# A change to a kernel

A Trainium2 kernel in raw Bass. Each change is traced through the code before it is run; then its result is given, and at the end why.

## The inputs

From the reference program:

~~~python
kernel_name = 'mk_decoder_preln_d1_seqx_r4_97a4d4'
~~~

The reference program's inputs, by name, type and shape:

~~~text
x: float32 [1, 2048, 256]
ctx_768: float32 [1, 1601, 192]
L0_attn_wavelengths: float32 [128]
L0_attn_phase_bias: float32 [128]
L0_attn_Wq: float32 [128, 256]
L0_attn_bq: float32 [128]
L0_attn_Wk: float32 [128, 256]
L0_attn_bk: float32 [128]
L0_attn_Wv: float32 [128, 256]
L0_attn_bv: float32 [128]
L0_attn_Wo: float32 [256, 128]
L0_attn_bo: float32 [256]
L0_xattn_Wq: float32 [256, 256]
L0_xattn_bq: float32 [256]
L0_xattn_Wk: float32 [192, 256]
L0_xattn_bk: float32 [256]
L0_xattn_Wv: float32 [192, 256]
L0_xattn_bv: float32 [256]
L0_xattn_W1: float32 [256, 512]
L0_xattn_b1: float32 [512]
L0_xattn_W2: float32 [512, 256]
L0_xattn_b2: float32 [256]
L0_ffn_W1: float32 [8, 256, 1024]
L0_ffn_b1: float32 [8, 1024]
L0_ffn_W2: float32 [8, 1024, 256]
L0_ffn_b2: float32 [8, 256]
L0_ffn_Wr: float32 [256, 8]
L0_ffn_br: float32 [8]
~~~

## The kernel

This version passes the check below. Parts that the changes do not touch are left out, as marked.

~~~python
from contextlib import ExitStack
import math
import concourse.bass as bass
from concourse import mybir
F32 = mybir.dt.float32
BF16 = mybir.dt.bfloat16
F16 = mybir.dt.float16
I32 = mybir.dt.int32
U32 = mybir.dt.uint32
ALU = mybir.AluOpType
ACT = mybir.ActivationFunctionType
AX = mybir.AxisListType
ds = bass.ds
P = 128
T = 2048
D = 256
KD = D // P
NT = T // P
QC = 512
NQ = T // QC
TPC = QC // P
HD = 128
S_PAIRS = NT // 2
M = 1601
YD = 192
YC = YD // 2
NH = 16
DH = D // NH
G = 4
NG = NH // G
MT = -(-M // P)
# ... lines 32 to 35 left out
E = 8
F = 1024
# ... lines 38 to 53 left out
class Chain:
    def __init__(self, eng, sem):
        self.eng, self.sem, self.base, self.n = eng, sem, 0, 0
    def inc(self, ins):
        self.n += 1
        ins.then_inc(self.sem, 1)
    def wait(self):
        self.eng.wait_ge(self.sem, self.base + self.n)
    def link(self, ins):
        self.inc(ins)
        self.wait()
# ... lines 65 to 71 left out
def layer(nc, a, out):
    ctx = ExitStack()
    with ctx:
        def sb(name, shape, dt=F32):
            return ctx.enter_context(nc.sbuf_tensor(name, shape, dt))
        def sem(name):
            return ctx.enter_context(nc.semaphore(name))
        k_parts = nc.dram_tensor("k_parts", [3, D, M], BF16, kind="Internal").ap()
        q_parts = nc.dram_tensor("q_parts", [3, D, T], BF16, kind="Internal").ap()
        x_rows = nc.dram_tensor("x_rows", [T, 2 * D], F32, kind="Internal").ap()
        out_rows = out.rearrange("b t n -> (b t) n")
        res = sb("res", [P, NT, D])
        w1e = sb("w1e", [P, KD * E * F])
        arena = sb("arena", [P, 16384])
        duo = sb("duo", [P, 4096 + 2048])
        pbuf = sb("pbuf", [P, 4, 1024])
        vbuf = sb("vbuf", [P, 3584])
        ident = sb("ident", [P, P])
        ones = sb("ones", [P, P])
        tri = sb("tri", [P, P])
        cols = sb("cols", [P, 13])
        rows = sb("rows", [P, 2 * D + E])
# ... lines 94 to 111 left out
        yT = w1e[0:YC, 0:2 * M].rearrange("p (c m) -> p c m", c=2)
        wk_x = w1e[0:YC, 3328:3840].rearrange("p (c n) -> p c n", c=2)
        wv_x = w1e[0:YC, 3840:4352].rearrange("p (c n) -> p c n", c=2)
        wqkv = w1e[:, 4352:5120].rearrange("p (w c n) -> p w c n", w=3, c=KD)
        bo_b = w1e[:, 9984:10240]
        wq_x = w1e[:, 15360:15872].rearrange("p (c n) -> p c n", c=KD)
        wo_s = w1e[:, 15872:16128]
        k_bf = w1e[:, 5120:5120 + 4864].bitcast(BF16)[:, 0:3 * KD * M].rearrange("p (j c m) -> p j c m", j=3, c=KD)
# ... lines 120 to 122 left out
        xT = [duo[:, 4096 + 1024 * b:5120 + 1024 * b].rearrange("p (k t) -> p k t", k=KD) for b in range(2)]
        sc_hi = [arena[:, 4096 * w:4096 * w + 2048].bitcast(F16).rearrange("p (c t) -> p c t", c=2) for w in range(2)]
        sc_lo = [arena[:, 4096 * w + 2048:4096 * w + 4096].bitcast(BF16).rearrange("p (c t) -> p c t", c=2) for w in range(2)]
        v_s = arena[:, 8192:10240].rearrange("p (t n) -> p t n", t=NT)
        aT = arena[:, 10240:10752]
        o_raw = arena[:, 10752:11264]
        th, tn = ([arena[:, c:c + 1024].rearrange("p (w n) -> p w n", w=2) for c in places] for places in ((11264, 14336), (12288, 10240)))
        acc0 = w1e[:, 12420:13444]
# ... lines 131 to 136 stand in the diff
        xn2 = arena[:, 13312:14336].rearrange("p (t n) -> p t n", t=TPC)
        qf = arena[:, 14336:15360].rearrange("p (c n) -> p c n", c=KD)
        w2_x = arena[:, 15360:16384].rearrange("p (f n) -> p f n", f=NF1)
        q_bf = w1e[:, 13824:13824 + 1536].bitcast(BF16).rearrange("p (j c n) -> p j c n", j=3, c=KD)
        def stack(base, width):
            return base[0:RS].bitcast(BF16).rearrange("p (h n) -> p h n", h=G)[:, :, 0:width]
        qst = [stack(w1e[:, 8324:12420], T), stack(arena[:, 4096:8192], T), stack(arena[:, 0:4096], T), stack(arena[:, 4096:8192], T)]
        kst = [stack(w1e[:, 5120:8322], M), stack(arena[:, 11396:14598], M), stack(arena[:, 8192:11394], M), stack(arena[:, 11396:14598], M)]
        gp = pbuf[:, :, :].rearrange("p a n -> p (a n)")[:, 0:M]
        gpT = pbuf[:, 2:4, :].rearrange("p a n -> p (a n)")[:, 0:MT * P].rearrange("p (t n) -> p t n", n=P)
# ... lines 147 to 153 stand in the diff
        xn = pbuf[:, :, :].rearrange("p a (t n) -> p (a t) n", n=D)
        hT = [pbuf[:, 2 + b, :].rearrange("p (f n) -> p f n", f=NF) for b in range(2)]
        vx = vbuf[:, 0:MT * NH * VW].rearrange("p (t n) -> p t n", t=MT)
        h_x = vbuf[:, 0:NF1 * QC].rearrange("p (f n) -> p f n", f=NF1)
        xn3T = vbuf[:, 2048:3072].rearrange("p (k n) -> p k n", k=KD)
        xgT = [vbuf[:, 2560 + 256 * b:2816 + 256 * b].rearrange("p (k n) -> p k n", k=KD) for b in range(2)]
        flat = res[:, :, :].rearrange("p t n -> p (t n)")
        b2e = flat[:, 0:E * D]
        xg = [flat[:, 2048 + 512 * b:2560 + 512 * b] for b in range(2)]
        rs = [flat[:, 3072 + D * b:3072 + D * b + D] for b in range(2)]
        ys = [flat[:, 3584 + D * b:3584 + D * b + D] for b in range(2)]
# ... lines 165 to 186 left out
        after = lambda i, n: duo[:, 4096 + 24 * i:4096 + 24 * i + n]
# ... lines 188 to 194 left out
        psum = ctx.enter_context(nc.psum_tensor("psum", [P, 8, 512], F32))
        ld_y = sem("ld_y"); ld_small = sem("ld_small"); ld_x = [sem(f"ld_x{q}") for q in range(NQ)]
        ld_ws = sem("ld_ws"); ld_wqkv = sem("ld_wqkv"); ld_w1e = sem("ld_w1e"); ld_w2e = sem("ld_w2e"); ld_b2e = sem("ld_b2e")
        consts = sem("consts"); late_consts = sem("late_consts")
        dve_own = sem("dve_own"); pool_own = sem("pool_own"); act_own = sem("act_own")
        k_proj = sem("k_proj"); k_evac = sem("k_evac"); k_split = sem("k_split"); k_stored = sem("k_stored")
        v_proj = sem("v_proj"); v_evac = sem("v_evac"); o_clear = sem("o_clear")
        col_ok = sem("col_ok"); xn_ok = sem("xn_ok"); norm_ok = sem("norm_ok"); xn_T = sem("xn_T"); xT_ok = sem("xT_ok")
# ... lines 203 to 210 stand in the diff
        bad_ok = sem("bad_ok"); bad_mm = sem("bad_mm"); flag_ok = sem("flag_ok")
        m_ld = sem("m_ld"); m_mm = sem("m_mm"); m_max = sem("m_max"); m_exp = sem("m_exp"); m_tr = sem("m_tr")
        m_pT = sem("m_pT"); m_pv = sem("m_pv"); m_out = sem("m_out"); m_red = sem("m_red")
        b2_added = sem("b2_added")
        f_tr = sem("f_tr"); f_xT = sem("f_xT"); f_h = sem("f_h"); f_relu = sem("f_relu"); f_y = sem("f_y"); f_res = sem("f_res")
        xn3_ok = sem("xn3_ok"); r_tr = sem("r_tr"); r_xT = sem("r_xT"); r_lg = sem("r_lg")
        r_sub = sem("r_sub"); r_exp = sem("r_exp"); r_one = sem("r_one"); r_rank = sem("r_rank"); r_used = sem("r_used"); r_blk = sem("r_blk")
        r_to = sem("r_to"); r_table = sem("r_table"); r_slots = sem("r_slots"); row_st = [sem(f"row_st{q}") for q in range(NQ)]
        g_ld = [sem(f"g_ld{b}") for b in range(2)]; g_tr = sem("g_tr"); g_xT = sem("g_xT"); g_h = sem("g_h")
        g_w = sem("g_w"); g_b1 = sem("g_b1"); g_act = sem("g_act"); g_y = sem("g_y"); g_ys = sem("g_ys")
# ... lines 221 to 230 stand in the diff
        XBQ, XBK, XB1 = 5, 7, 9
        b2_b, bv_b, br_b = rows[:, 0:D], rows[:, D:2 * D], rows[:, 2 * D:]
        def k_stack(eng, g, r):
            return eng.dma_start(kst[g][r * DH:(r + 1) * DH, :, :],
                                 k_parts[PARTS_K[r], g * G * DH:(g + 1) * G * DH, :].rearrange("(h d) m -> d h m", d=DH))
        @block.sync
        def _(sp):
            xv = a["x"].rearrange("b (t p) n -> p (b t) n", p=P)
            for q in range(NQ):
                sp.dma_start(res[:, q * TPC:(q + 1) * TPC, :], xv[:, q * TPC:(q + 1) * TPC, :]).then_inc(ld_x[q], 16)
                if q == 0:
                    sp.dma_start(wqkv, a["wqkv"].rearrange("w (c p) n -> p w c n", c=KD)).then_inc(ld_wqkv, 16)
            def q_stack(g, r, c0, cn, signal):
                sp.dma_start(qst[g][r * DH:(r + 1) * DH, :, c0:c0 + cn],
                             q_parts[PARTS_Q[r], g * G * DH:(g + 1) * G * DH, c0:c0 + cn].rearrange("(h d) t -> d h t", d=DH)
                             ).then_inc(signal, 16)
            for u in range(NQ):
                sp.wait_ge(q_split, u + 1)
                for j in range(3):
                    sp.dma_start(q_parts[j, :, u * QC:u * QC + QC].rearrange("(c p) t -> p c t", c=KD),
                                 q_bf[:, j]).then_inc(q_stored, 16)
                sp.wait_ge(q_stored, 48 * (u + 2))
                if u:
                    sp.wait_ge(st_q0, 96 * u)
                else:
                    sp.wait_ge(k_stored, 48)
                for r in range(6):
                    q_stack(0, r, u * QC, QC, st_q0)
            for g in range(1, NG):
                if g == 1:
                    sp.wait_ge(q_mm, 2 * NQ)
                    sp.wait_ge(q_split, NQ)
                if g == 3:
                    sp.wait_ge(c_mm, 2 * MT * NQ * 2)
                for r in range(6):
                    k_stack(sp, g, r).then_inc(st_ld[g], 16)
# ... lines 267 to 273 stand in the diff
            sp.wait_ge(flag_ok, 1)
            with sp.If(sp.value_load(again[0:1, 0:1], min_val=0, max_val=P) > 0):
                with sp.Fori(0, NH) as h:
                    sp.wait_ge(m_out, NT * h + 1)
                    for r in range(6):
                        sp.dma_start(gk[r * DH:(r + 1) * DH, :], k_parts[PARTS_K[r], ds(h * DH, DH), :]).then_inc(m_ld, 16)
                        sp.dma_start(gq[r * DH:(r + 1) * DH, :], q_parts[PARTS_Q[r], ds(h * DH, DH), :]).then_inc(m_ld, 16)
                sp.wait_ge(m_pv, NT * NH)
            sp.wait_ge(c_mm, 2 * MT * NQ * NG)
            sp.wait_ge(c_tr, NQ * NG)
            def w2(e):
                sp.dma_start(w2e[:, e, :].rearrange("p (f n) -> p f n", f=NF),
                             a["w2"][e].rearrange("(f p) n -> p f n", f=NF)).then_inc(ld_w2e, 16)
            def tokens(q):
                rows_v = x_rows.rearrange("(t p) n -> p t n", p=P)
                tiles = slice(q * TPC, (q + 1) * TPC)
                sp.wait_ge(xn3_ok, q + 1)
                sp.dma_start(rows_v[:, tiles, 0:D], xn[:, tiles, :]).then_inc(row_st[q], 16)
                sp.dma_start(rows_v[:, tiles, D:2 * D], res[:, tiles, :]).then_inc(row_st[q], 16)
# ... lines 293 to 297 left out
            sp.wait_ge(f_y, 2 * NQ)
            w2(E - 1)
            for q in range(NQ):
                sp.wait_ge(row_st[q], 32)
            sp.dma_start(b2e, a["b2"].partition_broadcast(P)).then_inc(ld_b2e, 16)
            sp.wait_ge(ld_b2e, 16)
        @block.gpsimd
        def _(pool):
# ... lines 306 to 308 left out
            ch.inc(pool.memset(ident[:, :], 0.0))
            ch.inc(pool.memset(tri[:, :], 1.0))
            ch.wait()
            pool.affine_select(out=ident[:, :], in_=ident[:, :], compare_op=ALU.not_equal, fill=1.0, base=0,
# ... lines 313 to 315 left out
            def low_parts(q):
                for w in range(2):
                    for c, src in ((1, th[q % 2]), (0, tn[q % 2])):
                        pool.wait_ge(sc_ok, 4 * q + 2 * w + 2 - c)
                        pool.tensor_tensor(sc_lo[w][:, c, q * QC:q * QC + QC], src[:, w], sc_hi[w][:, c, q * QC:q * QC + QC],
                                           ALU.subtract).then_inc(lo_ok, 1)
            def add_bo(q):
                pool.wait_ge(xn_ok, q + 1)
                r = res[:, q * TPC:(q + 1) * TPC, :]
                pool.tensor_tensor(r, r, bo_b.unsqueeze(1).to_broadcast([P, TPC, D]), ALU.add).then_inc(bo_added, 1)
            low_parts(0)
            pool.wait_ge(norm_ok, 1)
            for t in range(2 * TPC, NT):
                ins = pool.tensor_scalar(xn1[:, t, :], res[:, t, :], mv_late[:, t - 2 * TPC, 0:1], rstd_late[:, t - 2 * TPC:t - 2 * TPC + 1],
                                         ALU.subtract, ALU.mult)
# ... lines 331 to 346 left out
            ch.link(pool.tensor_tensor(kf, kf, k_bf[:, 0], ALU.subtract))
            ch.link(pool.tensor_copy(k_bf[:, 1], kf))
            ch.link(pool.tensor_tensor(kf, kf, k_bf[:, 1], ALU.subtract))
            pool.tensor_copy(k_bf[:, 2], kf).then_inc(k_split, 1)
            pool.wait_ge(k_split, 1)
            for j in range(3):
                pool.dma_start(k_parts[j].rearrange("(c p) m -> p c m", c=KD), k_bf[:, j]).then_inc(k_stored, 16)
# ... lines 354 to 359 stand in the diff
            for dst, pattern, first, per_row in ((revi[:, :], [[-1, E]], E, 0), (bl_i, [[1, 24]], 0, 0), (tile_i, [[1, NT]], 0, 0),
                                                 (lane, [[1, P]], 0, 0), (pad_row, [[1, 1]], T, 1), (own_row, [[1, 1]], 0, 1)):
                pool.iota(dst, pattern, base=first, channel_multiplier=per_row,
                          allow_small_or_imprecise_dtypes=True).then_inc(late_consts, 1)
            def gather(b, j):
# ... lines 365 to 398 left out
        def _(pe):
            def bank(i, n=512, p=P):
                return psum[0:p, i, 0:n]
# ... lines 402 to 424 left out
            def cross_keys(i):
# ... lines 426 to 433 left out
                for y in range(2):
                    mm = pe.matmul(bank(5 + i % 3, mn), wk_x[:, y, c * P:c * P + P], yT[:, y, m0:m0 + mn], start=(y == 0), stop=(y == 1))
                mm.then_inc(k_proj, 1)
            def cross_values(t):
                n = P if t < MT - 1 else MLAST
# ... lines 439 to 442 left out
                for y in range(2):
                    mm = pe.matmul(bank(5 + t % 3, D, n), yT[:, y, t * P:t * P + n], wv_x[:, y, :], start=(y == 0), stop=(y == 1))
                mm.then_inc(v_proj, 1)
            def scores(u, i):
                n = S_PAIRS * u + i
                if not (isinstance(u, int) and n < 2):
                    pe.wait_ge(s_exp, n - 1)
                if isinstance(u, int) and i % 2 == 0:
                    pe.wait_ge(lo_ok, 4 * (i // 2 + 1))
                for h in range(2):
                    kt = 2 * i + h
                    passes = [(k_, q_, c) for k_, q_ in ((sc_hi, sc_hi), (sc_hi, sc_lo), (sc_lo, sc_hi)) for c in range(2)]
                    for n_, (k_, q_, c) in enumerate(passes):
                        mm = pe.matmul(bank(2 * (i % 2) + h), k_[1][:, c, kt * P:kt * P + P], q_[0][:, c, ds(u * QC, QC)],
                                       start=(n_ == 0), stop=(n_ == len(passes) - 1))
                mm.then_inc(s_mm, 1)
            def pv(u, i):
                n = S_PAIRS * u + i
                pe.wait_ge(s_exp, n + 1)
                if isinstance(u, int) and u == 0 and i % 2 == 0:
                    pe.wait_ge(v_ok, max(i // 2 + 1, 2))
                if i == 0 and not (isinstance(u, int) and u == 0):
                    pe.wait_ge(o_evac, u)
                for h in range(2):
                    kt = 2 * i + h
                    mm = pe.matmul(bank(4), v_s[:, kt, :], pbuf[:, i % 4, h * QC:h * QC + QC], start=(kt == 0), stop=(kt == NT - 1))
                mm.then_inc(s_pv, 1)
            def tail_den(u):
                pe.wait_ge(acc_ok, u + 1)
                pe.matmul(bank(7), ones[:, :], acc1, start=True, stop=True).then_inc(den_mm, 1)
# ... lines 473 to 492 stand in the diff
                    if i:
                        pv(u, i - 1)
                    else:
                        pv(u - 1, S_PAIRS - 1)
                    if i == 1:
                        tail_den(u - 1)
                    if i == 3:
                        tail_wo(u - 1)
                    if i == 5:
                        tail_turn(u - 1)
                    if i == 6:
                        tail_q(u - 1)
# ... lines 505 to 510 left out
            for i in range(S_PAIRS):
# ... lines 512 to 530 left out
            for t in range(MT):
                cross_values(t)
            pe.wait_ge(v_evac, MT)
            pe.wait_ge(ld_ws, 80)
            with pe.Fori(1, NQ) as u:
                self_unit(u)
            pv(NQ - 1, S_PAIRS - 1)
# ... lines 538 to 550 stand in the diff
                n = P if t < MT - 1 else MLAST
                pe.wait_ge(c_exp, 2 * MT * u + 2 * t + 2)
                if t == 0 and isinstance(u, int) and u == 0:
                    pe.wait_ge(o_clear, 1)
                elif t == 0:
                    pe.wait_ge(c_evac, u)
                for h in range(G):
                    hh = g * G + h
                    mm = pe.matmul(psum[32 * h:32 * h + VW, 6, :], vx[0:n, t, hh * VW:(hh + 1) * VW],
# ... lines 560 to 571 stand in the diff
                for t in range(MT):
                    if t == 0 and not first:
                        c_values(u - 1, g_before, MT - 2)
                    c_scores(u, g, qc, t, 0)
                    if t >= 2:
                        c_values(u, g, t - 2)
                    elif t == 1 and not first:
# ... lines 579 to 593 stand in the diff
                cross_unit(qc, 0, qc, False)
            for g in range(1, NG):
                pe.wait_ge(st_ld[g], 12 * 16)
                cross_unit(NQ * g, g, 0, False)
                with pe.Fori(1, NQ) as qc:
# ... lines 599 to 605 stand in the diff
            with pe.If(pe.value_load(again[0:1, 0:1], min_val=0, max_val=P) > 0):
                with pe.Fori(0, NH) as h:
                    with pe.Fori(0, NT) as t:
                        i = h * NT + t
                        pe.wait_ge(m_ld, 12 * 16 * (h + 1))
                        pe.wait_ge(m_out, i + 1)
                        for c, (m0, mn) in enumerate(KCH):
                            mm = pe.matmul(bank(c, 401), gq[:, ds(t * P, P)], gk[:, m0:m0 + 401], start=True, stop=True)
                        mm.then_inc(m_mm, 1)
                        pe.wait_ge(m_exp, 2 * i + 2)
                        for k in range(MT):
                            n = P if k < MT - 1 else MLAST
                            mm = pe.transpose(psum[0:n, 4 + k // 4, (k % 4) * P:(k % 4) * P + P], gp[:, k * P:k * P + n], ident[:, :])
                        mm.then_inc(m_tr, 1)
                        pe.wait_ge(m_pT, 2 * i + 2)
                        for k in range(MT):
                            n = P if k < MT - 1 else MLAST
                            mm = pe.matmul(psum[:, 0, 0:VW], gpT[0:n, k, :], vx[0:n, k, ds(h * VW, VW)], start=(k == 0), stop=(k == MT - 1))
                        mm.then_inc(m_pv, 1)
                pe.wait_ge(m_out, NT * NH + 1)
            def f_turn(q):
                if q == 0:
                    pe.wait_ge(c_exp, 2 * MT * NQ * NG)
                    pe.wait_ge(c_xo, NQ * NG)
                for k in range(KD):
# ... lines 631 to 634 left out
                    for t in range(TPC):
                        mm = pe.transpose(bank(k)[:, t * P:t * P + P], xo[:, q * TPC + t, k * P:k * P + P], ident[:, :])
                    mm.then_inc(f_tr, 1)
            def f_up(q):
                pe.wait_ge(f_xT, 2 * q + 2)
                for f in range(NF1):
# ... lines 641 to 643 left out
                    for k in range(KD):
                        mm = pe.matmul(bank(2 + i % 3), w1_x[:, k, f * P:f * P + P], xT[q % 2][:, k, :], start=(k == 0), stop=(k == KD - 1))
                    mm.then_inc(f_h, 1)
            def f_down(q):
                pe.wait_ge(f_relu, NF1 * (q + 1))
                for t in range(TPC):
                    if q and t % 2 == 0:
                        pe.wait_ge(f_res, 2 * (q - 1) + t // 2 + 1)
                    for f in range(NF1):
                        mm = pe.matmul(psum[:, 6 + t // 2, (t % 2) * D:(t % 2) * D + D], h_x[:, f, t * P:t * P + P], w2_x[:, f, :],
# ... lines 654 to 708 left out
            def g_turn(b, j, half):
                pe.wait_ge(g_ld[j], 16 * (half + 1))
# ... lines 711 to 759 left out
        def _(act):
            act.dma_start(cols[:, :], a["cols"]).then_inc(ld_small, 16)
# ... lines 762 to 767 left out
            act.dma_start(wo_s, a["wo"]).then_inc(ld_ws, 16)
            act.dma_start(wq_x, a["xwq"].rearrange("(c p) n -> p c n", c=KD)).then_inc(ld_ws, 16)
# ... lines 770 to 772 left out
            def cross_key(i):
                (m0, mn), c = KCH[i // KD], i % KD
                act.wait_ge(k_proj, i + 1)
                act.activation(kf[:, c, m0:m0 + mn], psum[:, 5 + i % 3, 0:mn], ACT.Identity, bias=cols[:, XBK + c:XBK + c + 1],
# ... lines 777 to 779 left out
            def x_turned(q):
                for k in range(KD):
# ... lines 782 to 784 left out
                    act.copy(xT[q % 2][:, k, :], psum[:, turn_banks[q][k], :]).then_inc(xT_ok, 1)
            def angles(q):
                for w in range(2):
# ... lines 788 to 790 left out
                    act.activation(th[q % 2][:, w], psum[:, qk_banks[q][w], :], ACT.Identity, bias=bqk[:, w:w + 1], scale=inv_w[:, 0:1]).then_inc(th_ok, 1)
            def sines(q):
                chunk, th_q, tn_q = ds(q * QC, QC), th[q % 2], tn[q % 2]
                for w in range(2):
# ... lines 795 to 800 left out
                    act.activation(sc_hi[w][:, 0, chunk], tn_q[:, w], ACT.Sin, bias=half_pi[:, 0:1], scale=-1.0).then_inc(act_own, 1)
                    act.wait_ge(act_own, 4 * q + 2 * w + 2)
                    act.activation(tn_q[:, w], tn_q[:, w], ACT.Sin, bias=half_pi[:, 0:1], scale=-1.0).then_inc(sc_ok, 1)
            act.wait_ge(consts, 4)
            def exp_self(u, i):
                n = S_PAIRS * u + i
                act.wait_ge(s_mm, n + 1)
                first = isinstance(u, int) and u == 0
                if i >= 4:
                    act.wait_ge(s_pv, n - 3)
                    act.wait_ge(s_acc, (S_PAIRS - 1) * u + max(i - 4, 1))
                elif not first:
                    act.wait_ge(s_pv, n - 3)
                    act.wait_ge(s_acc, (S_PAIRS - 1) * (u - 1) + i + 4)
                act.activation(pbuf[:, i % 4, :], psum[:, 2 * (i % 2):2 * (i % 2) + 2, :].rearrange("p b n -> p (b n)"),
                               ACT.Exp, scale=1.0 / math.sqrt(HD)).then_inc(s_exp, 1)
# ... lines 817 to 829 stand in the diff
            x_turned(1)
            sines(0)
            angles(1)
            for i in range(S_PAIRS):
                exp_self(0, i)
# ... lines 835 to 851 left out
            def cross_value(t):
                n = P if t < MT - 1 else MLAST
                act.wait_ge(v_proj, t + 1)
                act.copy(vx[0:n, t, :].rearrange("p (h w) -> p h w", w=VW)[:, :, 0:DH],
                         psum[0:n, 5 + t % 3, 0:D].rearrange("p (h d) -> p h d", d=DH)).then_inc(v_evac, 1)
            for t in range(MT):
                cross_value(t)
            with act.Fori(1, NQ) as u:
                for i in range(S_PAIRS):
                    exp_self(u, i)
                    if i == 5:
# ... lines 863 to 873 stand in the diff
                        act.wait_ge(s_acc, (S_PAIRS - 1) * NQ)
                    if 2 <= t < MT - 1:
                        act.wait_ge(c_pv, MT * u + t - 1)
                    elif not isinstance(u, int):
# ... lines 878 to 888 stand in the diff
            act.wait_ge(flag_ok, 1)
            with act.If(act.value_load(again[0:1, 0:1], min_val=0, max_val=P) > 0):
                with act.Fori(0, NT * NH) as i:
                    act.wait_ge(m_max, i + 1)
                    sc_m = 1.0 / math.sqrt(DH)
                    act.activation(gp[:, 0:1600].rearrange("p (c n) -> p c n", c=4), psum[:, 0:4, 0:400], ACT.Exp,
                                   bias=small[:, 1:2], scale=sc_m).then_inc(m_exp, 1)
                    act.activation(gp[:, 1600:M], psum[:, 3, 400:401], ACT.Exp, bias=small[:, 1:2], scale=sc_m).then_inc(m_exp, 1)
                    act.wait_ge(m_tr, i + 1)
                    act.copy(gpT[:, 0:MT - 1, :], psum[:, 4:7, :].rearrange("p b (k n) -> p (b k) n", n=P)).then_inc(m_pT, 1)
                    act.copy(gpT[0:MLAST, MT - 1, :], psum[0:MLAST, 7, 0:P]).then_inc(m_pT, 1)
            def xn3_turned(q):
                for k in range(KD):
# ... lines 902 to 904 left out
                    act.copy(xn3T[:, k, :], psum[:, k, :]).then_inc(r_xT, 1)
            def turned(q):
                for k in range(KD):
                    act.wait_ge(f_tr, 2 * q + k + 1)
                    act.copy(xT[q % 2][:, k, :], psum[:, k, :]).then_inc(f_xT, 1)
            turned(0)
            for q in range(NQ):
                for f in range(NF1):
# ... lines 913 to 916 left out
                    act.activation(h_x[:, f, :], psum[:, 2 + i % 3, :], ACT.Relu, bias=cols[:, XB1 + f:XB1 + f + 1]).then_inc(f_relu, 1)
# ... lines 918 to 926 left out
            def rows_turned(b, j):
                act.wait_ge(g_tr, b + 1)
                if not (isinstance(b, int) and b < 2):
                    act.wait_ge(g_h, b - 1)
                act.copy(xgT[j], psum[:, 6, 0:KD * P].rearrange("p (k n) -> p k n", k=KD)).then_inc(g_xT, 1)
            def gelu(b, j):
                act.wait_ge(g_h, b + 1)
                if not (isinstance(b, int) and b < 2):
                    act.wait_ge(g_y, b - 1)
                act.wait_ge(g_b1, b + 1)
                for f in range(NF):
                    ins = act.activation(hT[j][:, f, :], psum[:, 2 * j + f // 4, (f % 4) * P:(f % 4) * P + P], ACT.Gelu, bias=b1b[j][:, f:f + 1])
# ... lines 939 to 959 left out
        def _(dve):
# ... lines 961 to 982 left out
            def rsqrt_norm(src, dst, signal, before_third=None):
                ch.link(norm_stats(src, stats, mv, nv[:, :], nt1[:, :], rstd[:, :], TPC, before_third))
                for t in range(TPC):
                    ins = dve.tensor_scalar(dst[:, t, :], src[:, t, :], mv[:, t, 0:1], rstd[:, t:t + 1], ALU.subtract, ALU.mult)
                    if t < TPC - 1:
                        ch.inc(ins)
                ins.then_inc(signal, 1)
            dve.memset(vx.rearrange("p t (h w) -> p t h w", w=VW)[:, :, :, DH:VW], 1.0).then_inc(ones_ok, 1)
            dve.memset(rmin[:, :, :], 1.0).then_inc(q_stored, 48)
# ... lines 992 to 994 left out
            def angles(q):
                for w in range(2):
# ... lines 997 to 999 left out
                    ch.link(dve.tensor_scalar(turns, turns, MAGIC, None, ALU.subtract))
# ... lines 1001 to 1009 left out
            ch.link(dve.tensor_scalar(inv_w[:, 1:2], cols[:, WL:WL + 1], 1e-8, None, ALU.add))
            ch.link(dve.reciprocal(inv_w[:, 0:1], inv_w[:, 1:2]))
            dve.tensor_scalar(bqk[:, 0:1], cols[:, BQ:BQ + 1], inv_w[:, 0:1], cols[:, PH:PH + 1], ALU.mult, ALU.add).then_inc(col_ok, 1)
            dve.tensor_scalar(bqk[:, 1:2], cols[:, BK:BK + 1], inv_w[:, 0:1], cols[:, PH:PH + 1], ALU.mult, ALU.add).then_inc(col_ok, 1)
# ... lines 1014 to 1018 left out
            norm_stats(res[:, 2 * TPC:NT, :], stats_late, mv_late, nv_late, nt_late, rstd_late, 2 * TPC).then_inc(norm_ok, 1)
# ... lines 1020 to 1022 left out
            def accumulate(u, i):
                a_ = acc0 if isinstance(u, int) else acc
                dve.wait_ge(s_exp, S_PAIRS * u + i + 1)
                if i == 1:
                    dve.tensor_tensor(a_, pbuf[:, 0, :], pbuf[:, 1, :], ALU.add).then_inc(s_acc, 1)
                else:
                    dve.wait_ge(s_acc, (S_PAIRS - 1) * u + i - 1)
                    dve.tensor_tensor(a_, a_, pbuf[:, i % 4, :], ALU.add).then_inc(s_acc, 1)
            def total(u):
                a_ = acc0 if isinstance(u, int) else acc
                dve.wait_ge(s_acc, (S_PAIRS - 1) * (u + 1))
                dve.tensor_tensor(acc1, a_[:, 0:QC], a_[:, QC:2 * QC], ALU.add).then_inc(acc_ok, 1)
                dve.wait_ge(acc_ok, u + 1)
            def tail_out(u):
                dve.wait_ge(s_pv, S_PAIRS * (u + 1))
                dve.tensor_copy(o_raw, psum[:, 4, :]).then_inc(o_evac, 1)
            def tail_norm(u):
                dve.wait_ge(den_mm, u + 1)
                ch.inc(dve.reciprocal(rden, psum[:, 7, :]))
                ch.wait()
                dve.wait_ge(o_evac, u + 1)
                ch.link(dve.tensor_tensor(aT, o_raw, rden, ALU.mult))
                dve.tensor_scalar(aT, aT, cols[:, BV:BV + 1], None, ALU.add).then_inc(aT_ok, 1)
            def tail_res(u):
# ... lines 1047 to 1053 stand in the diff
                dve.wait_ge(q_stored, 48 * (u + 1))
                ch.link(dve.tensor_copy(q_bf[:, 0], qf))
                ch.link(dve.tensor_tensor(qf, qf, q_bf[:, 0], ALU.subtract))
                ch.link(dve.tensor_copy(q_bf[:, 1], qf))
                ch.link(dve.tensor_tensor(qf, qf, q_bf[:, 1], ALU.subtract))
                dve.tensor_copy(q_bf[:, 2], qf).then_inc(q_split, 1)
            for i in range(1, S_PAIRS):
# ... lines 1061 to 1067 left out
            with dve.Fori(0, NQ - 1) as v:
                ch.enter(v, TAIL_LINKS)
                tail_out(v)
                for i in range(1, S_PAIRS):
                    accumulate(v + 1, i)
                    if i == 1:
                        tail_norm(v)
                    if i == 3:
                        tail_res(v)
# ... lines 1077 to 1094 stand in the diff
                    ch.inc(dve.tensor_tensor(rmin[:, :, :], rmin[:, :, :], rden_x[:, :, :], ALU.min))
                    heads = slice(g * G * DH, (g + 1) * G * DH)
                    ch.link(dve.tensor_tensor(xo[:, ds(qc * TPC, TPC), heads].rearrange("p t (h d) -> p t h d", d=DH),
                                              o_v[:, :, :, 0:DH], rden_x[:, :, :].unsqueeze(3).to_broadcast([P, TPC, G, DH]), ALU.mult))
                    dve.tensor_tensor(xo[:, ds(qc * TPC, TPC), heads], xo[:, ds(qc * TPC, TPC), heads],
# ... lines 1100 to 1102 left out
            dve.wait_ge(c_xo, NQ * NG)
# ... lines 1104 to 1108 left out
            with dve.If(dve.value_load(again[0:1, 0:1], min_val=0, max_val=P) > 0):
                dve.memset(small[:, 0:1], 0.0).then_inc(m_out, 1)
                with dve.Fori(0, NH) as h:
                    with dve.Fori(0, NT) as t:
# ... lines 1113 to 1121 left out
                        dve.scalar_tensor_tensor(out=duo[:, ds(t * D + h * DH, DH)], in0=psum[:, 0, 0:DH], scalar=rden_x[:, 0, 0:1],
                                                 in1=rows[:, ds(D + h * DH, DH)], op0=ALU.mult, op1=ALU.add).then_inc(m_out, 1)
            dve.wait_ge(b2_added, 1)
            def choose(q):
# ... lines 1126 to 1136 left out
                dve.tensor_tensor(l2[:, tiles, :], lg, lmax_b, ALU.subtract).then_inc(r_sub, 1)
# ... lines 1138 to 1163 left out
            for q in range(NQ):
# ... lines 1165 to 1169 left out
                def add(h):
                    dve.wait_ge(f_y, 2 * q + h + 1)
                    half = r[:, 2 * h:2 * h + 2, :].rearrange("p t n -> p (t n)")
                    dve.tensor_tensor(half, half, psum[:, 6 + h, :], ALU.add).then_inc(f_res, 1)
# ... lines 1174 to 1213 left out
            def weights(b, j):
# ... lines 1215 to 1218 left out
                dve.tensor_copy(w1s[j], w1v[:, :, ds(e * F, F)]).then_inc(g_w, 1)
                dve.tensor_copy(b1b[j], b1c[:, ds(e * NF, NF)]).then_inc(g_b1, 1)
# ... lines 1221 to 1237 left out
            def residuals(b, j, half):
                dve.wait_ge(g_ld[j], 16 * (half + 1))
                dve.tensor_copy(rs[j], xg[j][:, D:2 * D]).then_inc(g_rs, 1)
            def result(b, j, half):
                e = expert(b)
                dve.wait_ge(g_y, b + 1)
                if not (isinstance(b, int) and b < 2):
                    dve.wait_ge(g_st[j], 16 * half)
                dve.tensor_tensor(ys[j], psum[:, down_bank[j], 0:D], b2e[:, ds(e * D, D)], ALU.add).then_inc(g_sum, 1)
                dve.tensor_copy(gate_b, slot_gate[:, ds(b, 1)]).then_inc(g_gate, 1)
# ... lines 1248 to 1303 left out
~~~

## The check

Each version is built for the chip and then run in the instruction-level simulator with its race detector on. The run must end, and the outputs must be finite and agree with the reference within bounds. A version can fail by a data race, a semaphore race, a deadlock, NaN or inf, wrong values, a read of memory that it has not written, or a refusal by the build. The simulator fills memory that was never written with NaN and refuses most reads of bytes that still belong to an earlier tile.

## Change 1, to the kernel above

~~~diff
--- before.py
+++ after.py
@@ -131,6 +131,7 @@
         stats_late, mv_late = (w1e[:, c:c + 2 * TPC * n].rearrange("p (t n) -> p t n", n=n) for c, n in ((13508, 6), (13556, 2)))
         rstd_late, nt_late, nv_late = (w1e[:, c:c + 2 * TPC] for c in (13572, 13580, 13588))
         acc = arena[:, 11264:12288]
+        last_xT = acc.rearrange("p (k t) -> p k t", k=KD)
         acc1 = arena[:, 12288:12800]
         rden = arena[:, 12800:13312]
         turns = arena[:, 13312:13824]
@@ -147,7 +148,7 @@
         gq, gk = qst[2][:, 0, :], kst[2][:, 0, :]
         def p_slot(i):
             return pbuf[:, i % 4, :] if i < 2 * MT - 2 else duo[:, 4096 + 1024 * (i % 2):5120 + 1024 * (i % 2)]
-        oT = arena[:, 14848:14848 + QC]
+        oT = [w1e[:, 12420:12420 + QC]] + [arena[:, 14848:14848 + QC]] * (NG - 1)
         w2e = arena[:, :].rearrange("p (e n) -> p e n", e=E)
         w1v = w1e[:, :].rearrange("p (k n) -> p k n", k=KD)
         xn1 = w1e[:, 5120:9216].rearrange("p (t n) -> p t n", n=D)
@@ -203,8 +204,8 @@
         qkv_mm = sem("qkv_mm"); th_ok = sem("th_ok"); lo_ok = sem("lo_ok"); abs_ok = sem("abs_ok"); v_ok = sem("v_ok"); ones_ok = sem("ones_ok"); ang_ok = sem("ang_ok"); sc_ok = sem("sc_ok")
         bo_added = sem("bo_added")
         s_mm = sem("s_mm"); s_exp = sem("s_exp"); s_pv = sem("s_pv"); s_acc = sem("s_acc"); o_evac = sem("o_evac")
-        acc_ok = sem("acc_ok"); den_mm = sem("den_mm"); aT_ok = sem("aT_ok"); wo_mm = sem("wo_mm"); res_ok = sem("res_ok")
-        xn2_ok = sem("xn2_ok"); xn2_T = sem("xn2_T"); x2T_ok = sem("x2T_ok"); q_mm = sem("q_mm"); q_ok = sem("q_ok")
+        acc_ok = sem("acc_ok"); den_mm = sem("den_mm"); aT_ok = sem("aT_ok"); wo_mm = sem("wo_mm")
+        res_half = sem("res_half"); xn2_ok = sem("xn2_ok"); xn2_T = sem("xn2_T"); x2T_ok = sem("x2T_ok"); q_mm = sem("q_mm"); q_ok = sem("q_ok")
         q_split = sem("q_split"); q_stored = sem("q_stored")
         st_k0 = sem("st_k0"); st_q0 = sem("st_q0"); st_ld = [sem(f"st_ld{g}") for g in range(NG)]
         c_mm = sem("c_mm"); c_exp = sem("c_exp"); c_pv = sem("c_pv"); c_evac = sem("c_evac"); c_tr = sem("c_tr"); c_xo = sem("c_xo")
@@ -221,10 +222,7 @@
         g_st = [sem(f"g_st{b}") for b in range(2)]
         g_rs = sem("g_rs"); g_sum = sem("g_sum"); g_gate = sem("g_gate")
         block = ctx.enter_context(nc.Block())
-        tail_bank = lambda u: 4 if isinstance(u, int) else 6
-        q_bank = lambda u: 4 if isinstance(u, int) else 5
-        score_pairs = lambda u: 2 if isinstance(u, int) and u == 0 else 3
-        DEN, WO, TURN, QUERIES = 0, 4, 9, 11
+        DEN, WO, TURN, QUERIES = (0,), (4, 5), (10, 11), (12, 13)
         down_bank = (7, 4)
         BQ, PH, WL, BV = 0, 1, 2, 4
         BK = 3
@@ -267,7 +265,7 @@
                     q_stack(g, r, 0, T, st_ld[g])
                 if g == 2:
                     sp.wait_ge(c_mm, 2 * MT * NQ)
-                    sp.wait_ge(v_proj, MT)
+                    sp.wait_ge(c_tr, NQ)
                     for k in range(KD):
                         sp.dma_start(w1v[:, k, :].rearrange("p (e f) -> p e f", e=E),
                                      a["w1"][:, k * P:k * P + P, :].rearrange("e p f -> p e f")).then_inc(ld_w1e, 16)
@@ -354,6 +352,13 @@
             pool.wait_ge(k_stored, 48)
             for r in range(6):
                 k_stack(pool, 0, r).then_inc(st_k0, 16)
+            pool.wait_ge(q_ok, 2 * NQ)
+            pool.wait_ge(q_stored, 48 * NQ)
+            ch.link(pool.tensor_copy(q_bf[:, 0], qf))
+            ch.link(pool.tensor_tensor(qf, qf, q_bf[:, 0], ALU.subtract))
+            ch.link(pool.tensor_copy(q_bf[:, 1], qf))
+            ch.link(pool.tensor_tensor(qf, qf, q_bf[:, 1], ALU.subtract))
+            pool.tensor_copy(q_bf[:, 2], qf).then_inc(q_split, 1)
             pool.wait_ge(xn2_ok, NQ)
             pool.tensor_tensor(res[:, :, :], res[:, :, :], b2_b.unsqueeze(1).to_broadcast([P, NT, D]), ALU.add).then_inc(b2_added, 1)
             pool.wait_ge(f_h, 1)
@@ -473,20 +478,43 @@
             def tail_wo(u):
                 pe.wait_ge(aT_ok, u + 1)
                 for t in range(TPC):
-                    mm = pe.matmul(psum[:, tail_bank(u) + t // 2, (t % 2) * D:(t % 2) * D + D], aT[:, t * P:t * P + P], wo_s, start=True, stop=True)
+                    mm = pe.matmul(psum[:, 6 + t // 2, (t % 2) * D:(t % 2) * D + D], aT[:, t * P:t * P + P], wo_s, start=True, stop=True)
                 mm.then_inc(wo_mm, 1)
             def tail_turn(u):
                 pe.wait_ge(xn2_ok, u + 1)
                 for k in range(KD):
                     for t in range(TPC):
-                        mm = pe.transpose(psum[:, tail_bank(u) + k, t * P:t * P + P], xn2[:, t, k * P:k * P + P], ident[:, :])
+                        mm = pe.transpose(psum[:, 6 + k, t * P:t * P + P], xn2[:, t, k * P:k * P + P], ident[:, :])
                     mm.then_inc(xn2_T, 1)
             def tail_q(u):
                 pe.wait_ge(x2T_ok, 2 * u + 2)
                 for c in range(KD):
                     for k in range(KD):
-                        mm = pe.matmul(bank(q_bank(u) + c), wq_x[:, k, c * P:c * P + P], xT[0][:, k, :], start=(k == 0), stop=(k == KD - 1))
+                        mm = pe.matmul(bank(5 + c), wq_x[:, k, c * P:c * P + P], xT[0][:, k, :], start=(k == 0), stop=(k == KD - 1))
                     mm.then_inc(q_mm, 1)
+            def last_wo(h):
+                if h:
+                    pe.wait_ge(res_half, 1)
+                else:
+                    pe.wait_ge(aT_ok, NQ)
+                for t in (2 * h, 2 * h + 1):
+                    mm = pe.matmul(psum[:, 7, (t % 2) * D:(t % 2) * D + D], aT[:, t * P:t * P + P], wo_s, start=True, stop=True)
+                mm.then_inc(wo_mm, 1)
+            def last_turn(k):
+                if k:
+                    pe.wait_ge(x2T_ok, 2 * NQ - 1)
+                else:
+                    pe.wait_ge(xn2_ok, NQ)
+                for t in range(TPC):
+                    mm = pe.transpose(psum[:, 7, t * P:t * P + P], xn2[:, t, k * P:k * P + P], ident[:, :])
+                mm.then_inc(xn2_T, 1)
+            def last_q(c):
+                pe.wait_ge(x2T_ok, 2 * NQ)
+                if c:
+                    pe.wait_ge(q_ok, 2 * NQ - 1)
+                for k in range(KD):
+                    mm = pe.matmul(bank(7), wq_x[:, k, c * P:c * P + P], last_xT[:, k, :], start=(k == 0), stop=(k == KD - 1))
+                mm.then_inc(q_mm, 1)
             def self_unit(u):
                 for i in range(S_PAIRS):
                     scores(u, i)
@@ -538,13 +566,15 @@
             def c_scores(u, g, qc, t, hf):
                 n = P if t < MT - 1 else MLAST
                 i = 2 * t + hf
-                if i >= score_pairs(u):
-                    pe.wait_ge(c_exp, 2 * MT * u + i - score_pairs(u) + 1)
+                if isinstance(u, int) and u == 0 and i == 2:
+                    pe.wait_ge(o_evac, NQ)
+                if i >= 3:
+                    pe.wait_ge(c_exp, 2 * MT * u + i - 2)
                 elif not (isinstance(u, int) and u == 0):
                     pe.wait_ge(c_exp, 2 * MT * u - (2 * MT - 1 - [24, 25, 23][i]))
                 for h in range(2):
                     hh = 2 * hf + h
-                    mm = pe.matmul(bank(2 * (i % score_pairs(u)) + h, QC, n), kst[g][:, hh, t * P:t * P + n], qst[g][:, hh, ds(qc * QC, QC)],
+                    mm = pe.matmul(bank(2 * (i % 3) + h, QC, n), kst[g][:, hh, t * P:t * P + n], qst[g][:, hh, ds(qc * QC, QC)],
                                    start=True, stop=True)
                 mm.then_inc(c_mm, 1)
             def c_values(u, g, t):
@@ -560,12 +590,12 @@
                                    p_slot(2 * t + h // 2)[0:n, (h % 2) * QC:(h % 2) * QC + QC], start=(t == 0), stop=(t == MT - 1),
                                    tile_position=(0, 32 * h))
                 mm.then_inc(c_pv, 1)
-            def c_turn(u):
+            def c_turn(u, g):
                 pe.wait_ge(c_evac, u + 1)
                 if not (isinstance(u, int) and u == 0):
                     pe.wait_ge(c_xo, u)
                 for t in range(TPC):
-                    mm = pe.transpose(psum[:, 7, t * P:t * P + P], oT[:, t * P:t * P + P], ident[:, :])
+                    mm = pe.transpose(psum[:, 7, t * P:t * P + P], oT[g][:, t * P:t * P + P], ident[:, :])
                 mm.then_inc(c_tr, 1)
             def cross_unit(u, g, qc, first):
                 g_before = g if not isinstance(qc, int) else g - 1
@@ -579,15 +609,20 @@
                         c_values(u - 1, g_before, MT - 1)
                     c_scores(u, g, qc, t, 1)
                     if t == 3 and not first:
-                        c_turn(u - 1)
+                        c_turn(u - 1, g_before)
                     if first:
-                        for step, at in ((tail_den, DEN), (tail_wo, WO), (tail_turn, TURN), (tail_q, QUERIES)):
-                            if t == at:
-                                step(NQ - 1)
+                        last_tail(t)
+            def last_tail(t):
+                if t in DEN:
+                    tail_den(NQ - 1)
+                for step, places in ((last_wo, WO), (last_turn, TURN), (last_q, QUERIES)):
+                    if t in places:
+                        step(places.index(t))
             pe.wait_ge(st_k0, 96)
             pe.wait_ge(st_q0, 96)
             pe.wait_ge(s_exp, S_PAIRS * NQ)
             cross_unit(0, 0, 0, True)
+            last_tail(MT)
             pe.wait_ge(q_ok, 2 * NQ)
             with pe.Fori(1, NQ) as qc:
                 pe.wait_ge(st_q0, 96 * qc + 96)
@@ -599,7 +634,7 @@
                     cross_unit(qc + NQ * g, g, qc, False)
             c_values(NQ * NG - 1, NG - 1, MT - 2)
             c_values(NQ * NG - 1, NG - 1, MT - 1)
-            c_turn(NQ * NG - 1)
+            c_turn(NQ * NG - 1, NG - 1)
             pe.wait_ge(bad_ok, 1)
             pe.matmul(psum[:, 7, 0:1], ones[:, :], small[:, 0:1], start=True, stop=True).then_inc(bad_mm, 1)
             pe.wait_ge(flag_ok, 1)
@@ -817,13 +852,13 @@
             def tail_xT(u):
                 for k in range(KD):
                     act.wait_ge(xn2_T, 2 * u + k + 1)
-                    act.copy(xT[0][:, k, :], psum[:, tail_bank(u) + k, :]).then_inc(x2T_ok, 1)
+                    act.copy(xT[0][:, k, :], psum[:, 6 + k, :]).then_inc(x2T_ok, 1)
             def tail_q(u):
                 for c in range(KD):
                     act.wait_ge(q_mm, 2 * u + c + 1)
                     if c == 0 and not (isinstance(u, int) and u == 0):
                         act.wait_ge(q_split, u)
-                    act.activation(qf[:, c], psum[:, q_bank(u) + c, :], ACT.Identity, bias=cols[:, XBQ + c:XBQ + c + 1]).then_inc(q_ok, 1)
+                    act.activation(qf[:, c], psum[:, 5 + c, :], ACT.Identity, bias=cols[:, XBQ + c:XBQ + c + 1]).then_inc(q_ok, 1)
             x_turned(0)
             act.wait_ge(col_ok, 2)
             angles(0)
@@ -863,11 +898,14 @@
                         tail_xT(u - 1)
                     if i == 6:
                         tail_q(u - 1)
+            act.wait_ge(s_pv, S_PAIRS * NQ)
+            act.wait_ge(aT_ok, NQ - 1)
+            act.copy(o_raw, psum[:, 4, :]).then_inc(o_evac, 1)
             def exp_cross(u):
                 for i in range(2 * MT):
                     t = i // 2
                     n = P if t < MT - 1 else MLAST
-                    pair = 2 * (i % score_pairs(u))
+                    pair = 2 * (i % 3)
                     act.wait_ge(c_mm, 2 * MT * u + i + 1)
                     if isinstance(u, int) and i == 0:
                         act.wait_ge(s_pv, S_PAIRS * NQ)
@@ -878,11 +916,17 @@
                         act.wait_ge(c_pv, MT * u if t == MT - 1 else MT * u - 2 + t)
                     act.activation(p_slot(i)[0:n, :], psum[0:n, pair:pair + 2, :].rearrange("p b n -> p (b n)"),
                                    ACT.Exp, scale=1.0 / math.sqrt(DH)).then_inc(c_exp, 1)
-                    if isinstance(u, int):
-                        if i == 2 * TURN + 1:
-                            tail_xT(NQ - 1)
-                        if i == 2 * QUERIES + 1:
-                            tail_q(NQ - 1)
+                    if isinstance(u, int) and i % 2:
+                        if t in TURN:
+                            k = TURN.index(t)
+                            act.wait_ge(xn2_T, 2 * NQ - 1 + k)
+                            act.copy(last_xT[:, k, :], psum[:, 7, :]).then_inc(x2T_ok, 1)
+                        for c in range(KD):
+                            if t == min(QUERIES[c], MT - 1):
+                                act.wait_ge(q_mm, 2 * NQ - 1 + c)
+                                if c == 0:
+                                    act.wait_ge(q_split, NQ - 1)
+                                act.activation(qf[:, c], psum[:, 7, :], ACT.Identity, bias=cols[:, XBQ + c:XBQ + c + 1]).then_inc(q_ok, 1)
             exp_cross(0)
             with act.Fori(1, NQ * NG) as u:
                 exp_cross(u)
@@ -1047,7 +1091,15 @@
                 dve.wait_ge(wo_mm, u + 1)
                 r = res[:, ds(u * TPC, TPC), :]
                 ch.link(dve.tensor_tensor(r.rearrange("p t n -> p (t n)"), r.rearrange("p t n -> p (t n)"),
-                                          psum[:, tail_bank(u):tail_bank(u) + 2, :].rearrange("p b n -> p (b n)"), ALU.add))
+                                          psum[:, 6:8, :].rearrange("p b n -> p (b n)"), ALU.add))
+                rsqrt_norm(r, xn2, xn2_ok)
+            def last_res():
+                r = res[:, (NQ - 1) * TPC:NQ * TPC, :]
+                for h in range(2):
+                    dve.wait_ge(wo_mm, NQ + h)
+                    half = r[:, 2 * h:2 * h + 2, :].rearrange("p t n -> p (t n)")
+                    dve.tensor_tensor(half, half, psum[:, 7, :], ALU.add).then_inc(res_half, 1)
+                dve.wait_ge(res_half, 2)
                 rsqrt_norm(r, xn2, xn2_ok)
             def split_q(u):
                 dve.wait_ge(q_ok, 2 * u + 2)
@@ -1077,18 +1129,15 @@
                 total(v + 1)
                 split_q(v)
                 ch.leave(NQ - 1)
-            tail_out(NQ - 1)
             dve.memset(psum[:, 6, :], 0.0).then_inc(o_clear, 1)
             tail_norm(NQ - 1)
-            tail_res(NQ - 1)
-            split_q(NQ - 1)
-            dve.wait_ge(q_split, NQ)
+            last_res()
             for g in range(NG):
                 with dve.Fori(0, NQ) as qc:
                     ch.enter(qc, 3)
                     u = qc + NQ * g
                     dve.wait_ge(c_pv, MT * u + MT)
-                    dve.tensor_copy(oT, psum[:, 6, :]).then_inc(c_evac, 1)
+                    dve.tensor_copy(oT[g], psum[:, 6, :]).then_inc(c_evac, 1)
                     dve.wait_ge(c_tr, u + 1)
                     o_v = psum[:, 7, :].rearrange("p (t h w) -> p t h w", t=TPC, h=G)
                     ch.link(dve.reciprocal(rden_x[:, :, :], o_v[:, :, :, DH]))
~~~

### Trace

**1. The hunks, in order.**
- `last_xT`: a [P, 2, 512] view of `acc`, arena 11264:12288.
- `oT`: a list. Entry 0 is w1e 12420:12932; entries 1 to 3 are arena 14848:15360.
- Semaphores: `res_ok` goes, `res_half` comes.
- Bank lambdas go. DEN=(0,), WO=(4,5), TURN=(10,11), QUERIES=(12,13).
- sync: before the w1 load, `c_tr >= NQ` replaces `v_proj >= MT`.
- gpsimd: does the last q split after `k_stack(pool, 0, r)`.
- PE: ordinary tails use fixed banks. New `last_wo`, `last_turn`, `last_q` all use bank 7. Scores always use three pairs, with `o_evac >= NQ` before i=2. `c_turn` takes g. `last_tail(MT)` follows unit 0.
- act: copies bank 4 to `o_raw`, and does the last xT and q steps from bank 7.
- DVE: `last_res` replaces the last `tail_res`. The last `tail_out`, `split_q` and the `q_split` wait go. `oT[g]` is written.

**2. Ordinary tails.** NQ=4, MT=13. `tail_wo(u - 1)` and the other tails in `self_unit` follow a `pe.Fori(1, NQ)` register, so the old lambdas gave banks 6/7 and 5/6. The new constants are the same. The integer calls were the last tail, now replaced except `tail_den`.

**3. The move of tail_out to act.** PE finishes `pv(NQ - 1, S_PAIRS - 1)`, giving s_pv=32. Act waits for 32 and for aT_ok 3, then writes `o_raw`. The DVE read of `o_raw` for u=2 is linked before the instruction that raises aT_ok to 3, so the old data is consumed. Could act's increment of o_evac stand in for DVE's third? aT_ok 3 follows DVE's own wait for o_evac 3, so no. DVE's `tail_norm(3)` waits for o_evac 4 before reading `o_raw`.

**4. Banks 4 and 5 as score pair 2 in unit 0.** i=0 and i=1 use banks 0 to 3 after `s_exp` 32. i=2 writes bank 4, last read by act's copy, and PE waits for o_evac 4. Bank 5 was last read by act's `tail_q(2)`, earlier in act's FIFO than that copy, so the same wait covers it. Reuse: i=3 waits for c_exp 1, exactly exp 0. i=25 waits for 23, exp 22, and 22%3 = 25%3 = 1. Unit 1 waits for 25, 26 and 24, which are exps 24, 25, 23 in pairs 0, 1, 2. These now match unit 0's layout.

**5. Bank 6.** DVE's memset comes with no `tail_out` before it. Is bank 6 still being read? Its last reader is act's q copy for u=2, c=1, which gives q_ok 6. DVE's `split_q(2)` waited for q_ok 6. PE's first c_values waits for o_clear.

**6. Bank 7 through the last tail.**
- t=0: `tail_den(3)` waits for acc_ok 4. The previous bank 7 reader was act's xT copy, which PE waited for as x2T_ok 6 in `tail_q(2)`.
- DVE's reciprocal reads it; aT_ok 4 follows; `last_wo(0)` at t=4 waits for 4.
- wo_mm goes 3 to 4; DVE waits NQ+0=4, adds, res_half 1. `last_wo(1)` waits for 1 and gives wo_mm 5; DVE waits for 5 and gives res_half 2.
- `last_turn(0)` at t=10 waits for xn2_ok 4; xn2_T becomes 7. Act after exp 21 waits for 7, copies, x2T_ok 7. `last_turn(1)` at t=11 waits for 7, xn2_T 8. Act after exp 23 waits for 8, x2T_ok 8.
- `last_q(0)` at t=12 waits for 8, q_mm 7. Act after exp 25 waits for 7, copies, q_ok 7. `last_q(1)` in `last_tail(13)` waits for q_ok 7, q_mm 8; act gives q_ok 8.
- Unit 1's `c_turn` comes after PE's q_ok 8 wait.

Every write follows the last read, which satisfies the Trainium skill's PSUM page rule that engines be kept apart per bank and quadrant. Each output row is 512 fp32, one bank.

**7. Deadlock.** Is PE ever waiting ahead of what act needs? Act needs c_mm 22 before exp 21, and `c_scores(10,1)` is issued before `last_turn(0)`. Act needs c_mm 26 before exp 25, issued before `last_q(0)`. `c_scores(12,1)` needs c_exp 23, available before act's stall at xn2_T 8, and `last_turn(1)` has already been issued then. Act's p_slot waits at t up to 11 need values PE issues earlier in the same t or before. For t=12 no c_pv wait is used in unit 0. `min(QUERIES[c], MT - 1)` puts both q copies after exp 25. The order closes without a cycle.

**8. last_xT and the duo slots.** `p_slot(24)` is duo 4096:5120, the bytes of `xT[0]`; exp 24 may run before `last_q(0)`. The last transposed x is in `acc`, so no overlap arises. The last reader of `acc` is DVE's `total(3)`, before xn2_ok 4 on the DVE. `kst[1]` covers 11396:14598 and is loaded after `sp.wait_ge(q_mm, 2 * NQ)`, past both `last_q` reads. Both halves are written before x2T_ok 8.

**9. The split on gpsimd.** Pool waits for q_ok 8 and q_stored 192. DVE's memset gives 48 and units 0 to 2 give 144, so the sum is exactly 192 and `q_bf` is free. Unit 3's store itself waits for q_split 4, raised by Pool. Act waits for q_split 3 before overwriting `qf`, so DVE's reads are over. All operands are SBUF, as engine rules require; the steps are linked by `ch` and stay within each partition. Does placement block anything? PE needs st_k0 (issued earlier by Pool) and st_q0 96 (unit 0). Pool's q_ok wait is met from unit 0, and `b2_added` is needed only after cross attention.

**10. The oT regions.** The removed `dve.wait_ge(q_split, NQ)` protected arena 14848:15360, inside `qf`. For g=0 DVE writes w1e 12420:12932. `qst[0]` ends at 12420, `stats_late` begins at 13508, and `acc0`'s last read is DVE's own `total(0)`, waited through acc_ok. `kf` is defined in left-out lines; in any case its split precedes k_stored, hence st_k0, hence c_pv. For g=1 the first c_pv follows PE's wait on `st_ld[1]`, whose DMAs followed q_split 4, so Pool is finished with `qf`. Arena 14848 lies past `kst[1]`'s end, 14598.

The turn of unit 3 happens in `cross_unit(4, 1, 0, False)` with g_before=0, reading `oT[0]`. Register qc gives g_before=g. The final call uses NG-1. The pairing with DVE's `oT[g]` holds.

**11. The w1 load.** It overwrites `oT[0]`. `c_tr >= 4` is reached by unit 3's turn, the last reader. Matmuls complete in program order per the TensorE page, so the dropped v_proj wait is implied. The turn needs `st_ld[1]`, issued earlier by sync, so there is no cycle.

**12. Other arena loads.** For g=2, `kst[2]` 8192:11394 covers `aT` and `o_raw`; both last reads precede q_mm 8. `xn2`, `rden` and `acc1` under `kst[1]` also have their last reads before q_mm 8.

**13. DVE details.** `last_res` waits for res_half 2 before the norm reads `res`; Pool's b2 add waits for xn2_ok 4. The loop's link count is untouched. No printed line still uses `res_ok`.

**14. Weighing.** No fault was found. The riskiest new access is `last_xT` in `acc` beneath the coming `kst[1]` load, closed by `sp.wait_ge(q_mm, 2 * NQ)`; next is `oT[0]`, closed by `sp.wait_ge(c_tr, NQ)`. The residual risk lies in left-out lines. The forecast is a pass.

Verdict before the run: it passes the check (chance of passing: 88 in 100).

### Result

The version passed the check.

## Why change 1 passed

A near version failed with a data race:

~~~text
RaceCondition: Single-core race (core 0)
WRITE(duo) without proper synchronization with prior op WRITE(duo) which is Activation instruction #160, but this WRITE is only synchronized with Activation instructions through #157.
Prior Instruction I-4402 : ACT TensorCopy wait:S[xn2_T]>=8 out=[dt.float32@duo_set+4608:[[6144, 128], [1, 512]]] in=[dt.float32@psum_set+3584:[[4096, 128], [1, 512]]]  update:S[x2T_ok]++1
Current Instruction I-4404 : ACT Activation wait:S[c_mm]>=25 out=[dt.float32@duo_set+4096:[[6144, 65], [1, 1024]]] in=[dt.float32@psum_set:[[4096, 65], [1, 1024]], 0, 0.25, 0] func=ActivationFunctionType.Exp  update:S[c_exp]++1
~~~

From that version to this one (the hunks that bear on the fault; 7 others are left out):

~~~diff
--- before.py
+++ after.py
@@ -132,4 +132,5 @@
         rstd_late, nt_late, nv_late = (w1e[:, c:c + 2 * TPC] for c in (13572, 13580, 13588))
         acc = arena[:, 11264:12288]
+        last_xT = acc.rearrange("p (k t) -> p k t", k=KD)
         acc1 = arena[:, 12288:12800]
         rden = arena[:, 12800:13312]
@@ -513,5 +514,5 @@
                     pe.wait_ge(q_ok, 2 * NQ - 1)
                 for k in range(KD):
-                    mm = pe.matmul(bank(7), wq_x[:, k, c * P:c * P + P], xT[0][:, k, :], start=(k == 0), stop=(k == KD - 1))
+                    mm = pe.matmul(bank(7), wq_x[:, k, c * P:c * P + P], last_xT[:, k, :], start=(k == 0), stop=(k == KD - 1))
                 mm.then_inc(q_mm, 1)
             def self_unit(u):
@@ -920,5 +921,5 @@
                             k = TURN.index(t)
                             act.wait_ge(xn2_T, 2 * NQ - 1 + k)
-                            act.copy(xT[0][:, k, :], psum[:, 7, :]).then_inc(x2T_ok, 1)
+                            act.copy(last_xT[:, k, :], psum[:, 7, :]).then_inc(x2T_ok, 1)
                         for c in range(KD):
                             if t == min(QUERIES[c], MT - 1):
~~~

The easiest place to break is where the last transposed x is kept. `p_slot(24)` is `duo[:, 4096:5120]`, exactly `xT[0]`. ACT fills the x tile after exp 21 and exp 23, and exp 24 comes next. `last_q(0)` is issued only after `c_scores(12,1)`. `last_q(1)` also waits for `q_ok` 7, which ACT raises after exp 25. The line `last_xT = acc.rearrange("p (k t) -> p k t", k=KD)` puts the tile in arena 11264:12288. ACT's copy and the matmul in `last_q` both use it.

In the near version both used `xT[0]`. The message names the copy into duo 4608 (k=1, waiting `xn2_T` 8) and the Exp into duo 4096 over 65 partitions (`c_mm` 25, so i=24). No semaphore separates the two writes. That these two overlapping writes of ACT need synchronization comes from the message.

The kernel before change 1 also used `xT[0]`. There `tail_q(NQ - 1)` after exp 23 waited for `q_mm` 8, which followed both the copies and their readers.

Beyond that pair, the code shows `last_q(1)` must read after exp 24 has overwritten the tile in 65 partitions. That would give wrong queries on a chip as well (not run).

The trace in hindsight. Step 8 decided it: exp 24 takes the bytes of `xT[0]` and may run before `last_q(0)`, while the tile now lies in `acc`. Its bounds recount correctly: 11264:12288 for the tile, 11396:14598 for `kst[1]`, loaded after `q_mm` 8. Step 14 ranks the `kst[1]` load as riskiest, though the near run broke on the duo overlap that step 8 had closed.

Recounted: `q_stored` 48 + 144 = 192, unit 1 waits 25, 26, 24, `xn2_T` 7 and 8, `q_ok` 7 and 8.

Step 10 rests partly on the left-out definition of `kf`. The pass settles that doubt for the simulator.

To carry over. When a last pipeline stage is moved later inside another loop, list every slot that loop's remaining trips write, special last slots included, and check that the stage's buffer is not among them before its last reader is waited for.
